# A change to a kernel

A Trainium2 kernel in raw Bass. Each change is traced through the code before it is run; then its result is given, and at the end why.

## The inputs

The reference program's inputs, by name, type and shape:

~~~text
x: float32 [8, 512, 256]
ctx_1024: float32 [8, 1601, 256]
L0_attn_Wq: float32 [256, 256]
L0_attn_bq: float32 [256]
L0_attn_Wk: float32 [256, 256]
L0_attn_bk: float32 [256]
L0_attn_Wv: float32 [256, 256]
L0_attn_bv: float32 [256]
L0_attn_Wo: float32 [256, 256]
L0_attn_bo: float32 [256]
L0_attn_rel_k: float32 [41, 16]
L0_attn_rel_v: float32 [41, 16]
L0_xattn_wq: float32 [256, 1024]
L0_xattn_wk: float32 [256, 1024]
L0_xattn_wv: float32 [256, 1024]
L0_xattn_wo: float32 [1024, 256]
L0_xattn_bo: float32 [256]
L0_xattn_w1: float32 [256, 1024]
L0_xattn_b1: float32 [1024]
L0_xattn_w2: float32 [1024, 256]
L0_xattn_b2: float32 [256]
L0_xattn_ln1_g: float32 [256]
L0_xattn_ln1_b: float32 [256]
L0_xattn_ln2_g: float32 [256]
L0_xattn_ln2_b: float32 [256]
L0_ffn_w_gate: float32 [704, 256]
L0_ffn_w_up: float32 [704, 256]
L0_ffn_w_down: float32 [256, 704]
~~~

## The kernel

This version passes the check below. Parts that the changes do not touch are left out, as marked.

~~~python
import numpy as np
NB, S, E, H, HD = 8, 512, 256, 16, 16
T = S // 128
MAX_REL = 20
VD = HD + 1
EV = H * VD
BAND = 2 * MAX_REL
NREL = BAND + 1
PAD = MAX_REL
ROW = PAD + S + PAD
WIN = 128 + BAND
FAR = 128 + MAX_REL
NFAR = S - FAR
WP = WIN + NFAR
# ... lines 15 to 24 left out
FF = 704
NFF = (FF + 127) // 128
FLAST = FF - (NFF - 1) * 128
QB = 16
EPS = 1e-5
HG = 4
NG = H // HG
GR = 88
NGR = FF // GR
BIG = 3.0e38
BINADE, TO_ROUND = 0x40800000, 0x0B400000
ROUND = 1.5 * 2.0 ** 22
UNDER = 2.0 ** -24 - 1.0
ARENA = 26976
HC = H // 2
TAB0 = HC * NREL + 5 * 4 * VD + EV + 2 * E
START_MEMSETS = 3
# ... lines 42 to 48 stand in the diff
MP = NM // PASSES
FIRST = -6
MBANKS = (2, 3, 4, 5)
LOADS = ((0, 1), (1, 4), (4, 8), (8, 12), (12, 13))
EQ = HG * 128
SLOTS_AT = {("band", 0): (-6, -5), ("band", 1): (-4,), ("band", 2): (-3,), ("band", 3): (-2,),
            ("wo", 0): (-1,), ("wo", 1): (0,), ("wo", 2): (1,), ("wo", 3): (2,), "ln": (3, 4, 5, 6),
            ("x", -1): (7, 8, 9), ("x", 0): (10, 11, 12), ("x", 1): (13, 14), ("x", 2): (15, 16), ("x", 3): (17, 18),
            "yn": (19, 20, 21), ("h", 1): (22,), ("h", 3): (23,), ("h", 5): (24,), ("h", 7): (25,)}
SLOTS_Q = (0, 0, 0, 1, 1, 1, 2, 2)
NORM_AT = 5
LOADS_K = ((0, 3), (3, 6), (6, 8))
OWN = {"dve_start": 60, "dve_prep": 8, "dve_norm": 2, "dve_scale": 1, "dve_attn": 8, "dve_tail": 63,
       "pool_tail": 4}
def build(nc, bass, mybir, d, out):
# ... lines 64 to 68 left out
    with ctx:
# ... lines 70 to 72 left out
        def sem(name, start=1):
            made = ctx.enter_context(nc.semaphore(name))
            starts.append((made, start))
            return made
# ... lines 77 to 90 left out
        wgT, wuT, wdT = sb("wgT", [128, 2, FF]), sb("wuT", [128, 2, FF]), sb("wdT", [128, NFF, E])
# ... lines 92 to 99 left out
        am, qsc, qrc = (sb(n, [128, 2, FF // QB]) for n in ("am", "qsc", "qrc"))
# ... lines 101 to 103 left out
        arena = sb("arena", [128, ARENA])
        used = [0]
        def carve(n, shape, at=None):
            lo = used[0] if at is None else at
            used[0] = lo + n
            assert used[0] <= ARENA, used[0]
            v = arena[:, lo:lo + n]
            if len(shape) == 2:
                return v.rearrange("p (a b) -> p a b", a=shape[0])
            if len(shape) == 3:
                return v.rearrange("p (a b c) -> p a b c", a=shape[0], b=shape[1])
            return v
# ... lines 116 to 118 left out
        vcur_at = used[0]
        Vcur = carve(T * EV, (T, H, VD))
        ot_at = used[0]
        OT = carve(T * 512, (T, 512))
        far_at = used[0]
        Kfar = carve(H * NFAR // 2, (H * NFAR // 2,)).bitcast(bf16).rearrange("p (h s) -> p h s", h=H)
        band_at = used[0]
        Pband = carve(T * H * BAND, (T, H, BAND))
        only_attn = band_at + T * H * NREL + T * H
        Wz = carve(NFAR + 2 * HG * WP, (NFAR + 2 * HG * WP,), only_attn)
        Wn = Wz[:, NFAR:].rearrange("p (j c) -> p j c", c=WP)
# ... lines 130 to 137 left out
        ctx_at = used[0]
# ... lines 139 to 143 left out
        qparts, kparts = (carve(PARTS * 512, (PARTS * 512,), PARTS * 512 * i).bitcast(bf16)
                          .rearrange("p (i c s) -> p i c s", i=PARTS, c=2) for i in range(2))
        xnT, xn = carve(1024, (2, 512)), carve(1024, (T, E))
        assert used[0] <= H * S // 2 + H * 64
        QT, KT = (carve(1024, (2, S), ot_at + 1024 * i) for i in range(2))
        assert used[0] <= far_at
# ... lines 150 to 157 left out
        hT = carve(4096, (NF, 512), far_at)
        yr = carve(1024, (T, E))
        assert used[0] <= only_attn
        zf = carve(1024, (T, E), vcur_at)
        xq = zf
        gs = carve(2 * FF, (2, FF), only_attn)
        xqT = carve(1024, (2, 512))
        qv, qe = (carve(2 * FF, (2, FF)) for _ in range(2))
# ... lines 166 to 179 stand in the diff
        qw = carve(2 * FF, (2, FF))
        rel0 = carve(TAB0, (TAB0,))
        PS = ctx.enter_context(nc.psum_tensor("PS", [128, 8 * 512], f32))
        def bank(i, lo=0, hi=512, parts=128):
            return PS[0:parts, i * 512 + lo:i * 512 + hi]
        bias_scr, prob_scr, q_scr, k_scr, far_scr = d["bias_scr"], d["prob_scr"], d["q_scr"], d["k_scr"], d["far_scr"]
        waits_alone = sem("waits_alone")
        consts_loaded = sem("consts_loaded")
# ... lines 188 to 220 left out
        vcur_ready = sem("vcur_ready")
# ... lines 222 to 225 left out
        eb_stored = [sem(f"eb_stored{g}") for g in range(NG)]
# ... lines 227 to 240 left out
        gt_psum = sem("gt_psum")
        gt_act = sem("gt_act")
        gt_dve = sem("gt_dve")
        kvt_psum = sem("kvt_psum")
        kvt_ready = sem("kvt_ready")
        m_psum = sem("m_psum")
        m_act = sem("m_act")
        part0_ready = sem("part0_ready")
# ... lines 249 to 254 stand in the diff
        scores_ready = sem("scores_ready")
        scores_biased = sem("scores_biased")
        margins_zero = sem("margins_zero")
        far_ready = sem("far_ready")
        far_part = sem("far_part")
        win_loaded = [sem("win_loaded0"), sem("win_loaded1")]
        probs_ready = sem("probs_ready")
        p_stored = [sem("p_stored0"), sem("p_stored1")]
# ... lines 263 to 301 left out
        quant_v = sem("quant_v")
# ... lines 303 to 306 left out
        xqT_psum = sem("xqT_psum")
        xqT_ready = sem("xqT_ready")
        gu_psum = sem("gu_psum")
        silu_ready = sem("silu_ready")
# ... lines 311 to 313 left out
        dn_psum = sem("dn_psum")
        out_ready = sem("out_ready")
        out_stored = sem("out_stored")
        class Steps:
# ... lines 318 to 324 left out
            def close(self):
                assert self.n == OWN[self.name], (self.name, self.n)
# ... lines 327 to 332 left out
        def norm_stats(eng, st, srcs, var, lo=0, have_stats=False):
            hi = lo + len(srcs)
            for i, x in zip(range(lo, hi), srcs):
# ... lines 336 to 339 left out
            for i in range(lo, hi):
                st(eng.bn_aggr(mv[:, i, :], bnst[:, i, :]))
            eng.wait_ge(st.sem, st.all())
            eng.tensor_scalar(rstd[:, lo:hi], mv[:, lo:hi, 1], EPS, None, ALU.add).then_inc(var, 1)
        def norm_apply(eng, srcs, outs, done, inv, turn, lo=0):
            eng.wait_ge(inv, turn + 1)
            for i, (x, y) in enumerate(zip(srcs, outs)):
                eng.tensor_scalar(y, x, mv[:, lo + i, 0:1], rstd[:, lo + i:lo + i + 1], ALU.subtract, ALU.mult).then_inc(done, 1)
# ... lines 348 to 364 left out
        def quant_divide(eng, X, p, parts, n):
            eng.tensor_tensor(qv[0:parts, p, 0:n].rearrange("p (b c) -> p b c", c=QB),
                              X.rearrange("p (b c) -> p b c", c=QB), bcast(qrc[0:parts, p, 0:n // QB], QB),
                              ALU.mult).then_inc(quant_v, 1)
        def quant_round(eng, st, p, parts, n, k):
            v, e, q = qv[0:parts, p, 0:n], qe[0:parts, p, 0:n], qc[0:parts, p, 0:n]
            eng.wait_ge(quant_v, k + 2)
            st(eng.tensor_scalar(e.bitcast(i32), v.bitcast(i32), BINADE, TO_ROUND, ALU.bitwise_and, ALU.bitwise_or))
            eng.wait_ge(st.sem, st.all())
            st(eng.scalar_tensor_tensor(v, e, ROUND, v, ALU.max, ALU.add))
# ... lines 375 to 381 left out
        wjobs = [("g", GR, 2 * E, i) for i in range(NGR // 2)] + [("u", GR, 2 * E, i) for i in range(NGR // 2)] \
            + [("d", 128, FF, i) for i in range(2)]
        NQ0 = len(wjobs)
        XQ = 2
        NXQ = T // XQ
        TROOTS = 3 + NXQ
        QPB = NXQ + T
# ... lines 389 to 403 left out
        def all_slots(slot, nb):
            for i in range(FIRST, CSTEPS):
                slot(nb, i)
# ... lines 407 to 413 left out
        def _(sp):
# ... lines 415 to 430 left out
            def load_ctx(nb):
                for k, (lo, hi) in enumerate(LOADS):
                    if hi < CT:
                        src = d["ctx"][ds(nb, 1), lo * 128:hi * 128, :].rearrange("o (k p) e -> p (o k) e", p=128)
                        sp.dma_start(cn[:, lo:hi, :], src).then_inc(ctx_loaded[k], 16)
                    else:
                        src = d["ctx"][ds(nb, 1), lo * 128:CTX, :].rearrange("o p e -> (o p) e")
                        sp.dma_start(cn[0:CLAST, lo, :], src).then_inc(ctx_loaded[k], 16)
# ... lines 439 to 442 left out
            def load_q(nb, t, g):
                sp.dma_start(Qp[:, g * HG:(g + 1) * HG, :],
                             q_scr[:, g * HG:(g + 1) * HG, t * 128:(t + 1) * 128]).then_inc(q_loaded[g], 16)
            def heads_out(dst, slot, c):
                return dst[slot * HD:(slot + 1) * HD, c * HC:(c + 1) * HC, :].rearrange("d h s -> h d s")
            def store_eb(nb, t, g):
                sp.wait_ge(eb_ready, NG * (T * nb + t) + g + 2)
                sp.sem_inc(waits_alone, 1)
                sp.dma_start(bias_scr[t, g * HG:(g + 1) * HG].rearrange("h (p r) -> p h r", r=SKEW)[:, :, BAND:BAND + 128],
                             Eb[:, eb_slot(t, g), :, :]).then_inc(eb_stored[g], 16)
            def load_window(nb, t, g):
                m = (nb * T + t) * NG + g
# ... lines 455 to 462 left out
            def first_window(nb, g, done):
                sp.wait_ge(bias_stored, 16 * T * (nb + 1) + 1)
                sp.sem_inc(waits_alone, 1)
                sp.wait_ge(done, NQ0 + nb * QPB + 1)
                sp.sem_inc(waits_alone, 1)
                load_window(nb, 0, g)
            def prepare(nb):
# ... lines 470 to 472 left out
                sp.sem_inc(waits_alone, 1)
                for i in range(PARTS):
                    for c in range(2):
                        sp.dma_start(heads_out(k_scr, i, c), kparts[:, i, c, :]).then_inc(parts_stored, 16)
                sp.wait_ge(far_ready, 3 * (nb + 1) + 1)
                sp.sem_inc(waits_alone, 1)
                sp.wait_ge(far_part, 2 * (nb + 1) + 1)
# ... lines 480 to 493 stand in the diff
                sp.sem_inc(waits_alone, 1)
                for lo, hi in LOADS_K:
# ... lines 496 to 511 stand in the diff
                    sp.sem_inc(waits_alone, 1)
                    sp.dma_start(prob_scr[t, g * HG:(g + 1) * HG, 0:128 * WIN].rearrange("h (p r) -> p h r", r=WIN),
                                 P[:, (g % 2) * HG:(g % 2 + 1) * HG, t * 128:t * 128 + WIN]).then_inc(p_stored[g % 2], 16)
                def load_band(t, g):
                    sp.wait_ge(p_stored[g % 2], 16 * ((b * T + t) * 2 + g // 2 + 1) + 1)
                    sp.sem_inc(waits_alone, 1)
                    sp.dma_start(Pband[:, t, g * HG:(g + 1) * HG, :],
                                 prob_scr[t, g * HG:(g + 1) * HG, :].rearrange("h (p r) -> p h r", r=SKEW)[:, :, 0:BAND]).then_inc(band_loaded[t], 16)
                def attn_tile(t, last):
                    for g in range(NG):
                        if g + 2 < NG:
                            load_window(b, t, g + 2)
                        elif not last:
                            load_window(b, t + 1, g + 2 - NG)
                        if not last:
# ... lines 527 to 529 left out
                            store_eb(b, t + 1, g)
# ... lines 531 to 533 left out
                    load_band(t, NG - 1)
                for t in range(T):
                    attn_tile(t, t == T - 1)
                sp.wait_ge(pv_done, T * NG * (b + 1) + 1)
                sp.sem_inc(waits_alone, 1)
                sp.wait_ge(mass_ready, T * NG * (b + 1) + 1)
# ... lines 540 to 544 left out
                prepare(b + 1)
                def store_out(t):
                    sp.wait_ge(out_ready, T * b + t + 2)
                    sp.sem_inc(waits_alone, 1)
                    sp.dma_start(out[ds(b, 1), t * 128:(t + 1) * 128, :].rearrange("o p e -> (o p) e"),
                                 yout[:, t, :]).then_inc(out_stored, 16)
                store_out(0)
                first_window(b + 1, 0, quant_v)
# ... lines 553 to 558 stand in the diff
            for k in range(2):
                sp.wait_ge(win_loaded[k], 16 * (T * 2 * NB + 1) + 1)
            for g in range(NG):
                sp.wait_ge(q_loaded[g], 16 * (T * NB + 1) + 1)
        @block.gpsimd
        def _(pool):
            pool.memset(mhalf[:], -0.5).then_inc(setup_pool, 1)
            pool.memset(zeros[:], 0.0).then_inc(setup_pool, 1)
            pool.memset(arena[:, 0:H * SKEW], 0.0).then_inc(setup_pool, 1)
            pool.wait_ge(consts_loaded, 16 * 11 + 1)
            for k, (kind, parts, n, i) in enumerate(wjobs):
# ... lines 570 to 574 left out
            def slot(nb, s):
# ... lines 576 to 582 left out
            def add_bo(nb):
                pool.wait_ge(xn_ready, T * (nb + 1) + 1)
                pool.sem_inc(waits_alone, 1)
                pool.tensor_tensor(xin[:], xin[:], rows[:, V_BO:V_BO + 1, :].broadcast_to([128, T, E]), ALU.add)\
                    .then_inc(xb_ready, 1)
            def far_edge(nb, t, g):
                if t == 0 and g == 0:
                    pool.wait_ge(r_act, 2 * T * (nb + 1) + 1)
                    pool.sem_inc(waits_alone, 1)
                if t:
                    pool.wait_ge(eb_stored[(g + 2) % NG], 16 * (T * nb + t + (1 if g >= 2 else 0)) + 1)
                    pool.sem_inc(waits_alone, 1)
                pool.tensor_tensor(Eb[:, eb_slot(t, g), :, :], tail_mask[:].unsqueeze(1).broadcast_to([128, HG, 128]),
                                   bcast(Rb[:, t, g * HG:(g + 1) * HG, BAND], 128), ALU.mult).then_inc(eb_ready, 1)
            def key_rest(nb):
                pool.wait_ge(far_ready, 3 * nb + 2)
                pool.sem_inc(waits_alone, 1)
                pool.wait_ge(part0_ready, 2 * nb + 2)
                pool.sem_inc(waits_alone, 1)
                pool.tensor_tensor(Krest[:], KT[:], kparts[:, 0], ALU.subtract).then_inc(rest_ready, 1)
            def far_rest(nb):
                pool.wait_ge(far_part, 2 * nb + 2)
                pool.sem_inc(waits_alone, 1)
                pool.tensor_tensor(KfarT, KfarT, farparts[0], ALU.subtract).then_inc(far_ready, 1)
            def query_rest(nb):
                pool.wait_ge(part0_ready, 2 * nb + 3)
                pool.sem_inc(waits_alone, 1)
                pool.tensor_tensor(Qrest, QT[:], qparts[:, 0], ALU.subtract).then_inc(rest_ready, 1)
            def last_part(nb, i):
                parts, rest = ((kparts, Krest), (qparts, Qrest))[i]
                pool.wait_ge(part1_ready, 2 * nb + i + 2)
                pool.sem_inc(waits_alone, 1)
                pool.tensor_tensor(parts[:, 2], rest, parts[:, 1], ALU.subtract).then_inc(part2_ready, 1)
            def last_far(nb):
                pool.wait_ge(far_part, 2 * nb + 3)
                pool.sem_inc(waits_alone, 1)
                pool.wait_ge(m2_psum, T * nb + 1)
                pool.sem_inc(waits_alone, 1)
                pool.tensor_tensor(farparts[2], KfarT, farparts[1], ALU.subtract).then_inc(far_ready, 1)
            def margins(g):
# ... lines 623 to 629 stand in the diff
                pool.wait_ge(v_ready, 2 * (nb + 1) + 1)
                pool.sem_inc(waits_alone, 1)
                pool.memset(Vcur[:, :, :, HD:VD].rearrange("p t h o -> p (t h) o"), 1.0).then_inc(vcur_ready, 1)
                pool.tensor_copy(Vcur[:, 0, :, 0:HD], V[:, 0, :].rearrange("p (h d) -> p h d", d=HD)).then_inc(vcur_ready, 1)
                for t in range(1, T):
                    pool.tensor_tensor(Vcur[:, t, :, 0:HD], V[:, t, :].rearrange("p (h d) -> p h d", d=HD),
                                       rows[:, V_EDGE, :].rearrange("p (h d) -> p h d", d=HD), ALU.add).then_inc(vcur_ready, 1)
            all_slots(slot, 0)
            root(pool, rstd[:, 0:T], x_var, x_rstd, 1)
            add_bo(0)
            key_rest(0)
            far_rest(0)
            last_part(0, 0)
            last_far(0)
            query_rest(0)
            last_part(0, 1)
            for g in range(NG):
                far_edge(0, 0, g)
# ... lines 648 to 662 stand in the diff
                    pool.sem_inc(waits_alone, 1)
                    pool.tensor_tensor(prod[:], P[:, (g % 2) * HG:(g % 2 + 1) * HG, t * 128 + BAND:t * 128 + BAND + 128],
                                       mass_mask[:].unsqueeze(1).broadcast_to([128, HG, 128]), ALU.mult).then_inc(mass_mul, 1)
                for t in range(T):
                    for g in range(NG):
                        if t + 1 < T:
                            far_edge(b, t + 1, g)
                        edge_mass(t, g)
# ... lines 671 to 680 left out
                for t in range(T):
                    pool.wait_ge(qx_ready, T * b + t + 2)
                    pool.sem_inc(waits_alone, 1)
                    pool.tensor_tensor(yr[:, t, :], Qx[:, t, :], rows[:, V_XBO, :], ALU.add).then_inc(y_res, 1)
# ... lines 685 to 689 left out
                for t in range(T):
                    pool.wait_ge(y_ready, T * b + t + 2)
                    pool.sem_inc(waits_alone, 1)
                    st(pool.tensor_tensor(yr[:, t, :], y[:, t, :], rows[:, V_XB2, :], ALU.add))
                    pool.wait_ge(st.sem, st.all())
                    pool.sem_inc(waits_alone, 1)
                    pool.tensor_tensor(yr[:, t, :], yr[:, t, :], xin[:, t, :], ALU.add).then_inc(y2_res, 1)
# ... lines 697 to 701 left out
                def finish_xq(i):
                    quant_finish(pool, xq[:, XQ * i:XQ * (i + 1), :].rearrange("p a b -> p (a b)"), i % 2, 128, XQ * E,
                                 NQ0 + b * QPB + i)
                def divide(t):
                    pool.wait_ge(quant_s, T * b + t + 2)
                    pool.sem_inc(waits_alone, 1)
                    quant_divide(pool, gs[:, t % 2, :], t % 2, 128, FF)
                def finish(t):
                    quant_finish(pool, qc[:, t % 2, :], t % 2, 128, FF, NQ0 + b * QPB + NXQ + t)
# ... lines 711 to 719 left out
                query_rest(b + 1)
                divide(0)
                last_part(b + 1, 1)
                finish_xq(1)
                divide(1)
                finish(0)
                divide(2)
                far_edge(b + 1, 0, 0)
# ... lines 728 to 747 stand in the diff
            def evac_g(nb, p):
                act.wait_ge(cg_done, cstep(nb, (p + 1) * CT - 1))
                act.activation(Gs[:, p * MP:p * MP + 2, :].rearrange("p a b -> p (a b)"), bank(4), ACT.Copy).then_inc(g_act, 1)
            def slot(nb, s):
                j = s + 3
                if 0 <= j < CSTEPS:
                    n = crows(j % CT)
                    act.wait_ge(ck_psum, cstep(nb, j))
# ... lines 756 to 787 left out
            def key_part0(nb):
                act.wait_ge(kT_ready, 2 * (nb + 1) + 1)
                act.activation(kparts[:, 0], KT[:], ACT.Copy).then_inc(part0_ready, 1)
            def far_part0(nb):
                act.wait_ge(far_ready, 3 * nb + 2)
                act.activation(farparts[0], KfarT, ACT.Copy).then_inc(far_part, 1)
# ... lines 794 to 796 left out
            def far_part1(nb):
                act.wait_ge(far_ready, 3 * nb + 3)
                act.activation(farparts[1], KfarT, ACT.Copy).then_inc(far_part, 1)
# ... lines 800 to 803 left out
            def query_part0(nb):
                act.wait_ge(qT_ready, 2 * (nb + 1) + 1)
                act.activation(qparts[:, 0], QT[:], ACT.Copy).then_inc(part0_ready, 1)
            def query_part1(nb):
                act.wait_ge(rest_ready, 2 * nb + 3)
                act.activation(qparts[:, 1], Qrest, ACT.Copy).then_inc(part1_ready, 1)
# ... lines 810 to 819 left out
            def store_band(nb, t):
                act.wait_ge(r_act, 2 * (T * nb + t + 1) + 1)
                act.dma_start(bias_scr[t].rearrange("h (p r) -> p h r", r=SKEW)[:, :, 0:BAND],
                              Rb[:, t, :, 0:BAND]).then_inc(bias_stored, 16)
            all_slots(slot, 0)
# ... lines 825 to 836 left out
            query_part1(0)
            for t in range(T):
                copy_r(0, t)
            for t in range(T):
                store_band(0, t)
            with act.Fori(0, NB) as b:
                def slots(at):
                    for s in SLOTS_AT[at]:
                        slot(b + 1, s)
                def exps(t, h):
                    g, j = divmod(h, HG)
                    tile = b * T + t
                    u, m = tile * H + h, tile * NG + g
# ... lines 850 to 858 left out
                def evac(t, h):
                    m, j = (b * T + t) * NG + h // HG, h % HG
# ... lines 861 to 863 left out
                def attn_act(t, last):
                    for h in range(H):
# ... lines 866 to 869 left out
                        if t == 0 and h == HG - 1:
                            act.wait_ge(out_stored, 16 * T * b + 1)
                        if h % HG != DVE_EVAC:
                            evac(t, h)
                    act.wait_ge(pv_done, (b * T + t + 1) * NG + 1)
                    if t >= 2:
                        act.wait_ge(eb_stored[t], 16 * T * (b + 1) + 1)
                    if not last:
                        act.activation(Vcur[:, t + 1, :, 0:HD], V[:, t + 1, :].rearrange("p (h d) -> p h d", d=HD), ACT.Copy)\
# ... lines 879 to 919 left out
                    act.wait_ge(h_psum, NF * b + f + 2)
                    act.activation(hT[:, f, :], bank(f % 4), ACT.Gelu, bias=cols[:, 4 + f:5 + f]).then_inc(h_ready, 1)
                    if f % 2:
                        slots(("h", f))
                evac_g(b + 1, 1)
                def copy_xq(i):
                    act.wait_ge(xqT_psum, NXQ * b + i + 2)
                    act.activation(xqT[:, :, XQ * i * 128:XQ * (i + 1) * 128],
                                   bank(3 * (i + 1)).rearrange("p (c t) -> p c t", c=2), ACT.Copy).then_inc(xqT_ready, 1)
                def silu(t):
                    act.wait_ge(gu_psum, T * b + t + 2)
                    g0 = (t % 2) * 3 * 512
# ... lines 932 to 939 stand in the diff
                    act.activation(hqT[:, t % 2, 4, :], bank(7, 0, 128), ACT.Copy).then_inc(ht_ready, 1)
                    act.activation(hqT[0:FLAST, t % 2, 5, :], bank(7, 128, 256, FLAST), ACT.Copy).then_inc(ht_ready, 1)
                copy_xn(b + 1)
                copy_key(b + 1)
                copy_gt(b + 1)
                key_part0(b + 1)
                far_part0(b + 1)
                key_part1(b + 1)
                far_part1(b + 1)
                copy_m(b + 1)
                copy_query(b + 1)
# ... lines 951 to 971 stand in the diff
        @block.vector
        def _(dve):
            st = Steps(dve_start, "dve_start")
            dve.wait_ge(consts_loaded, 16 * 11 + 1)
            dve.sem_inc(waits_alone, 1)
            dve.tensor_tensor(cols[:, C_FAR:C_FAR + 1], cols[:, C_FAR:C_FAR + 1], cols[:, C_FAR + 1:C_FAR + 2], ALU.subtract)\
                .then_inc(tables_ready, 1)
            o = HC * NREL
# ... lines 980 to 986 left out
            dve.tensor_tensor(rows[:, V_BV, :], rows[:, V_BV, :], rel0[:, o + EV:o + EV + E], ALU.add).then_inc(tables_ready, 1)
# ... lines 988 to 1000 left out
            for k, (kind, parts, n, i) in enumerate(wjobs):
# ... lines 1002 to 1024 left out
            def slot(nb, s):
                i = s - FIRST
                if i < CT:
                    n, p = crows(i), i % 2
                    st = Steps(dve_norm, "dve_norm", nb * CT + i)
                    k = [k for k, (lo, hi) in enumerate(LOADS) if lo <= i < hi][0]
# ... lines 1031 to 1036 left out
                    dve.tensor_scalar(crs[0:n, p:p + 1], cmv[0:n, p, 1:2], EPS, None, ALU.add).then_inc(c_var, 1)
                    st.close()
                j = s + 2
                if 0 <= j < CSTEPS:
# ... lines 1041 to 1043 left out
                    st(dve.tensor_reduce(css[0:n, j % 2, :], csq[0:n, j % 2, :].rearrange("p (h c) -> p h c", c=XD), AX.X, ALU.add))
# ... lines 1045 to 1048 left out
                if 0 <= i < CT:
# ... lines 1050 to 1057 left out
                    dve.scalar_tensor_tensor(x, x, crs[0:n, p:p + 1], rows[0:n, V_B1, :], ALU.mult, ALU.add)\
# ... lines 1059 to 1074 left out
                    dve.tensor_tensor(KVT[:, 4 * j:4 * j + 4, :], bank(4 + j).rearrange("p (a b) -> p a b", a=4),
                                      pair_mask[:].unsqueeze(1).broadcast_to([128, 4, 128]), ALU.mult).then_inc(kvt_ready, 1)
            def far_keys(nb):
                dve.wait_ge(kT_ready, 2 * (nb + 1) + 1)
                dve.tensor_scalar(KfarT, KT[:, :, FAR:S], cols[:, C_FAR:C_FAR + 1], None, ALU.add).then_inc(far_ready, 1)
            all_slots(slot, 0)
            evac_g(0, 1)
            norm_x(0)
# ... lines 1083 to 1089 stand in the diff
                def bias(t, h):
                    g, j = divmod(h, HG)
                    tile = b * T + t
                    u = tile * H + h
                    at = NFAR + ((g % 2) * HG + j) * WP + PAD - t * 128
                    if j == 0:
                        dve.wait_ge(win_loaded[g % 2], 16 * (tile * 2 + g // 2 + 1) + 1)
                    dve.wait_ge(scores_ready, u + 2)
                    dve.sem_inc(waits_alone, 1)
                    dve.tensor_tensor_reduce(out=bank(j), in0=bank(j), in1=Wz[:, at:at + S], scale=-0.25, scalar=BIG,
                                             op0=ALU.add, op1=ALU.min, accum_out=nmax[:, j:j + 1]).then_inc(scores_biased, 1)
                def evac(t, h):
                    m, j = (b * T + t) * NG + h // HG, h % HG
# ... lines 1103 to 1105 left out
                def edge_sum(t, g):
                    m = (b * T + t) * NG + g
                    dve.wait_ge(mass_mul, m + 2)
                    dve.tensor_reduce(mass[:, t, g * HG:(g + 1) * HG], prod, AX.X, ALU.add).then_inc(mass_ready, 1)
# ... lines 1110 to 1132 left out
                def combine(t):
                    dve.wait_ge(f_psum, T * b + t + 2)
                    summed = bank(2 + t % 2, 0, EV).rearrange("p (h c) -> p h c", c=VD)
                    st(dve.reciprocal(rl[:, t, :], summed[:, :, HD]))
                    dve.wait_ge(st.sem, st.all())
                    st(dve.tensor_tensor(Oraw[:, t, :].rearrange("p (h c) -> p h c", c=HD), summed[:, :, 0:HD], bcast(rl[:, t, :], HD),
                                         ALU.mult))
                    dve.wait_ge(st.sem, st.all())
                    dve.tensor_tensor(Oraw[:, t, :], Oraw[:, t, :], rows[:, V_BV, :], ALU.add).then_inc(attn_ready, 1)
# ... lines 1142 to 1148 left out
                for t in range(T):
                    dve.wait_ge(wo_psum, T * b + t + 2)
                    dve.wait_ge(xb_ready, b + 2)
                    dve.tensor_tensor(xin[:, t, :], xin[:, t, :], bank(2 + t % 2, 0, E), ALU.add).then_inc(x1_ready, 1)
# ... lines 1153 to 1163 left out
                dve.tensor_scalar(rstd[:, 0:T], mv[:, 0:T, 1], EPS, None, ALU.add).then_inc(t_var, 1)
# ... lines 1165 to 1168 left out
                dve.tensor_scalar(rstd2[:], mv[:, 0:T, 1], EPS, None, ALU.add).then_inc(t_var, 1)
# ... lines 1170 to 1180 left out
                dve.tensor_scalar(QnT[:, 1, :], bank(1), cols[:, C_G1 + 1:C_G1 + 2], cols[:, C_B1 + 1:C_B1 + 2], ALU.mult, ALU.add).then_inc(qnT_ready, 1)
                def sum_q(t):
                    p = t % 2
                    dve.wait_ge(sq_ready, T * b + t + 2)
                    st(dve.tensor_reduce(ss[:, p, :], sq.rearrange("p (h c) -> p h c", c=XD), AX.X, ALU.add))
# ... lines 1186 to 1198 left out
                for t in range(T):
# ... lines 1200 to 1210 left out
                    dve.tensor_tensor(y[:, t, :], yr[:, t, :], bank(7, 256, 512), ALU.add).then_inc(y_ready, 1)
# ... lines 1212 to 1218 left out
                dve.tensor_scalar(rstd[:, 0:T], mv[:, 0:T, 1], EPS, None, ALU.add).then_inc(t_var, 1)
# ... lines 1220 to 1225 left out
                dve.tensor_scalar(ynT[:, 1, :], bank(3), cols[:, C_G2 + 1:C_G2 + 2], cols[:, C_B2 + 1:C_B2 + 2], ALU.mult, ALU.add).then_inc(ynT_ready, 1)
# ... lines 1227 to 1230 left out
                def add_x2(t):
                    dve.wait_ge(m2_psum, T * b + t + 2)
                    dve.wait_ge(y2_res, T * b + t + 2)
                    dve.tensor_tensor(x2[:, t, :], yr[:, t, :], bank(t % 2, 0, E), ALU.add).then_inc(x2_ready, 1)
                def stats_x2(i):
                    dve.wait_ge(x2_ready, T * b + XQ * (i + 1) + 1)
                    norm_stats(dve, st, [x2[:, t, :] for t in range(XQ * i, XQ * (i + 1))], t_var, XQ * i)
                def scale_xq(i):
                    some = range(XQ * i, XQ * (i + 1))
                    norm_apply(dve, [x2[:, t, :] for t in some], [zf[:, t, :] for t in some], zf_ready, t_rstd,
                               TROOTS * b + 4 + i, XQ * i)
                    dve.wait_ge(zf_ready, T * b + XQ * (i + 1) + 1)
                    quant_scale(dve, st, zf[:, XQ * i:XQ * (i + 1), :].rearrange("p a b -> p (a b)"), i % 2, 128, XQ * E,
                                NQ0 + b * QPB + i)
                def count_xq(i):
                    quant_round(dve, st, i, 128, XQ * E, NQ0 + b * QPB + i)
                def gate_h(t):
                    g0 = (t % 2) * 3 * 512
                    dve.wait_ge(silu_ready, T * b + t + 2)
                    dve.tensor_tensor(gs[:, t % 2, :], gs[:, t % 2, :], PS[:, g0 + FF:g0 + 2 * FF], ALU.mult).then_inc(hh_ready, 1)
                    dve.wait_ge(hh_ready, T * b + t + 2)
                    quant_scale(dve, st, gs[:, t % 2, :], t % 2, 128, FF, NQ0 + b * QPB + NXQ + t, divide=False)
                def count_h(t):
# ... lines 1254 to 1262 stand in the diff
                stats_x2(0)
                copy_gt(b + 1)
                far_keys(b + 1)
                scale_xq(0)
                add_x2(2)
                mask_kv(b + 1)
                count_xq(0)
                add_x2(3)
                stats_x2(1)
                scale_xq(1)
                gate_h(0)
                count_xq(1)
                gate_h(1)
                count_h(0)
                gate_h(2)
# ... lines 1278 to 1289 stand in the diff
                return pe.matmul(o, l, r, start=start, stop=stop, **kw)
            def tr(o, i):
                return pe.transpose(o, i, ident[0:i.shape[0], 0:i.shape[0]])
            pe.wait_ge(consts_loaded, 16 * 11 + 1)
            pe.sem_inc(waits_alone, 1)
            for k, (kind, parts, n, i) in enumerate(wjobs):
                pe.wait_ge(quant_out, 2 + k + 2)
                if k:
                    pe.wait_ge(qwT_ready, 2 * k + 1)
                if kind == "d":
                    for c in range(NFF):
                        w = min(128, FF - c * 128)
# ... lines 1302 to 1307 left out
            pe.wait_ge(qwT_ready, 2 * NQ0 + 1)
# ... lines 1309 to 1313 left out
            def slot(nb, s):
# ... lines 1315 to 1401 left out
            all_slots(slot, 0)
# ... lines 1403 to 1407 left out
            project_query(0)
            project_v(0)
            for t in range(T):
                relative(0, t)
            with pe.Fori(0, NB) as b:
                def slots(at):
                    for s in SLOTS_AT[at]:
                        slot(b + 1, s)
# ... lines 1416 to 1423 stand in the diff
                    u = (b * T + t) * H + h
                    near = min(t * 128 + FAR, S)
                    if j == 0:
                        pe.wait_ge(q_loaded[g], 16 * (b * T + t + 1) + 1)
                    if t or g:
                        pe.wait_ge(probs_ready, u - HG + 2)
                    i = mm(bank(j, 0, near), Qp[:, h, :], Kp[:, h, 0:near], True, True)
                    if near < S:
                        i = mm(bank(j, near, S), Qp[:, h, :], Kfar[:, h, near - FAR:NFAR], True, True)
                    i.then_inc(scores_ready, 1)
                def transpose_probs(t, h):
                    tile = b * T + t
                    g, j = divmod(h, HG)
                    m = tile * NG + g
                    pe.wait_ge(probs_ready, tile * H + h + 2)
                    if j == 3:
                        pe.wait_ge(pt_copied[1], m + 2)
                    else:
                        pe.wait_ge(pt_copied[0], 3 * m + (0, 2, 1)[j] - 2 + 3)
                    for k in range(T):
                        i = tr(bank(TBANKS[j], k * 128, (k + 1) * 128),
                               P[:, g % 2 * HG + j, PAD + k * 128:PAD + (k + 1) * 128])
                    i.then_inc(transposed, 1)
                def weigh(t, g):
# ... lines 1448 to 1453 stand in the diff
                    for k in range(T):
                        for j in range(HG):
                            h = g * HG + j
                            i = mm(PS[32 * j:32 * j + VD, 6 * 512 + g * 128:6 * 512 + (g + 1) * 128],
                                   Vcur[:, k, h, :], PTs[:, j, k * 128:(k + 1) * 128],
                                   g == 0 and k == 0, True, skip_group_check=True)
                    i.then_inc(pv_done, 1)
                def attn_pe(t, last):
                    for g in range(NG):
# ... lines 1463 to 1471 left out
                    weigh(t, NG - 1)
# ... lines 1473 to 1478 left out
                def transpose_band(t):
                    pe.wait_ge(fa_act, T * b + t + 1)
                    pe.wait_ge(fa_dve, 2 * (T * b + t) + 1)
                    pe.wait_ge(band_loaded[t], 16 * NG * (b + 1) + 1)
                    pe.wait_ge(mass_ready, (T * b + t + 1) * NG + 1)
# ... lines 1484 to 1489 left out
                def weigh_band(t):
# ... lines 1491 to 1496 left out
                    for g in range(NG):
# ... lines 1498 to 1584 left out
                def transpose_xq(i):
                    pe.wait_ge(quant_out, 2 + NQ0 + b * QPB + i + 2)
# ... lines 1587 to 1593 left out
                    ins.then_inc(xqT_psum, 1)
                def gate_up(t):
                    if t == 0:
                        pe.wait_ge(x2_ready, T * (b + 1) + 1)
                    if t == 1:
                        pe.wait_ge(v_ready, 2 * (b + 2) + 1)
                    if t >= 2:
                        pe.wait_ge(hh_ready, T * b + t)
                    pe.wait_ge(xqT_ready, NXQ * b + t // XQ + 2)
                    g0 = (t % 2) * 3 * 512
                    for w, o, lo, hi in ((wgT, 0, 0, 512), (wgT, 0, 512, FF), (wuT, FF, 0, 1024 - FF), (wuT, FF, 1024 - FF, FF)):
                        for c in range(2):
                            i = mm(PS[:, g0 + o + lo:g0 + o + hi], xqT[:, c, t * 128:(t + 1) * 128], w[:, c, lo:hi], c == 0, c == 1)
                    i.then_inc(gu_psum, 1)
                def down(t):
                    pe.wait_ge(quant_out, 2 + NQ0 + b * QPB + NXQ + t + 2)
                    if t == 0:
                        pe.wait_ge(r_act, 2 * T * (b + 2) + 1)
                    for c in range(NFF):
                        w = min(128, FF - c * 128)
                        i = tr(bank(6 + c // 4, (c % 4) * 128, (c % 4 + 1) * 128, w), qc[:, t % 2, c * 128:c * 128 + w])
                    i.then_inc(ht_psum, 1)
                    pe.wait_ge(ht_ready, 3 * (T * b + t + 1) + 1)
                    if t == 0:
                        pe.wait_ge(hh_ready, T * b + 4)
                    if t >= 2:
                        pe.wait_ge(out_ready, T * b + t)
                    for c in range(NFF):
                        w = min(128, FF - c * 128)
                        i = mm(bank(t % 2, 0, E), hqT[0:w, t % 2, c, :], wdT[0:w, c, :], c == 0, c == NFF - 1)
                    i.then_inc(dn_psum, 1)
# ... lines 1625 to 1632 left out
                context_out(b + 1)
                project_query(b + 1)
                transpose_xq(0)
                gate_up(0)
                project_v(b + 1)
                relative(b + 1, 0)
                gate_up(1)
                relative(b + 1, 1)
# ... lines 1641 to 1650 stand in the diff
    f = np.float32
    def halves(w):
        return np.ascontiguousarray(w.reshape(-1, 128, w.shape[1]).transpose(1, 0, 2))
    d = {"x": np.concatenate([a["x"], np.zeros((1, S, E), f)]), "ctx": np.concatenate([a["ctx_1024"], np.zeros((1, CTX, E), f)])}
    d["wq"], d["wk"] = halves(a["L0_attn_Wq"].T), halves(a["L0_attn_Wk"].T)
    d["wv"], d["wo"] = halves(a["L0_attn_Wv"].T), halves(a["L0_attn_Wo"].T)
    d["cwq"], d["cwk"], d["cwv"] = (halves(a["L0_xattn_" + n]) for n in ("wq", "wk", "wv"))
    d["cwo"], d["w1"], d["w2"] = (halves(a["L0_xattn_" + n]) for n in ("wo", "w1", "w2"))
# ... lines 1659 to 1665 left out
    d["cols"] = np.concatenate([a["L0_attn_bq"].reshape(2, 128).T, a["L0_attn_bk"].reshape(2, 128).T,
                                a["L0_xattn_b1"].reshape(8, 128).T]
                               + [a["L0_xattn_" + n].reshape(2, 128).T for n in ("ln1_g", "ln1_b", "ln2_g", "ln2_b")]
                               + [np.tile(rk[r], 128 // HD)[:, None] for r in (BAND, 0)], axis=1)
    def tables(kt, vt):
        bk = np.zeros((128, HC, NREL), f)
        for j in range(HC):
            bk[j * HD:(j + 1) * HD, j, :] = kt.T
        bv = np.zeros((H, BAND, H, VD), f)
        br = np.zeros((H, H, VD), f)
        for h in range(H):
            bv[h, :, h, 0:HD] = vt[0:BAND]
            br[h, h, 0:HD] = vt[BAND]
# ... lines 1679 to 1700 left out
def kernel(**inputs):
# ... lines 1702 to 1710 left out
    d["q_scr"] = nc.dram_tensor("q_scr", [len(SLOTS_Q) * HD, H, S], mybir.dt.bfloat16, kind="Internal").ap()
    d["k_scr"] = nc.dram_tensor("k_scr", [PARTS * HD, H, S], mybir.dt.bfloat16, kind="Internal").ap()
    d["far_scr"] = nc.dram_tensor("far_scr", [PARTS * HD, H, NFAR], mybir.dt.bfloat16, kind="Internal").ap()
    out = nc.dram_tensor("out", [NB, S, E], mybir.dt.float32, kind="ExternalOutput").ap()
# ... lines 1715 to 1717 left out
~~~

## The check

Each version is built for the chip and then run in the instruction-level simulator with its race detector on. The run must end, and the outputs must be finite and agree with the reference within bounds. A version can fail by a data race, a semaphore race, a deadlock, NaN or inf, wrong values, a read of memory that it has not written, or a refusal by the build. The simulator fills memory that was never written with NaN and refuses most reads of bytes that still belong to an earlier tile. The race detector takes semaphore waits and drains, with what follows from them, as order. Queue order serves between TensorE's matmuls and transposes, except in the row-tile case below; on another engine it does not order a compute instruction's write after an earlier compute instruction's read, whatever the distance. It also counts as data races, when nothing orders them, two engines on one PSUM bank and 32-partition quadrant, reads included; two matmuls from different row tiles of one tiling mode into one bank and quadrant; and two Pool instructions in which different Q7 cores both read or both write the same 16 partitions, the cores being counted from each operand's start partition. A wait on an engine's compute instruction covers its earlier compute instructions. Most reads of SBUF or PSUM bytes last written under another tensor's name are refused, padding included.

## Change 1, to the kernel above

~~~diff
--- before.py
+++ after.py
@@ -42,7 +42,7 @@
 PARTS = 3
 TBANKS = (4, 5, 7, 5)
 DVE_EVAC = 1
-STORES = 4 * PARTS + 16
+STORES = 2 * PARTS + 16
 PASSES = 2
 CSTEPS = PASSES * CT
 HALF = INNER // PASSES
@@ -166,14 +166,14 @@
         gt_at = used[0]
         used[0] += 2 * 2 * FF
         qc = carve(2 * FF, (2, FF))
-        hq_at = used[0]
         hqT = carve(2 * NFF * 128, (2, NFF, 128))
         x2 = carve(1024, (T, E))
         yout = x2
         GT = [carve(1024, (NM, 128), gt_at), xn.rearrange("p t e -> p (t e)").rearrange("p (m c) -> p m c", c=128)]
-        KfarT = carve(2 * NFAR, (2, NFAR), hq_at)
+        KfarT = carve(2 * NFAR, (2, NFAR), gt_at + 1024)
         farparts = [carve(NFAR, (NFAR,), at).bitcast(bf16).rearrange("p (c s) -> p c s", c=2)
                     for at in (used[0], used[0] + NFAR, far_at)]
+        assert 1024 + 4 * NFAR <= 4 * FF
         raw_wg = carve(NGR * E, (NGR, E), H * SKEW)
         raw_wu = carve(NGR * E, (NGR, E))
         raw_wd = carve(2 * FF, (2, FF))
@@ -249,6 +249,7 @@
         rest_ready = sem("rest_ready")
         part1_ready = sem("part1_ready")
         part2_ready = sem("part2_ready")
+        far_stored = sem("far_stored")
         parts_stored = sem("parts_stored")
         k_loaded = sem("k_loaded")
         q_loaded = [sem(f"q_loaded{g}") for g in range(NG)]
@@ -480,14 +481,25 @@
                 sp.sem_inc(waits_alone, 1)
                 for i in range(PARTS):
                     for c in range(2):
-                        sp.dma_start(heads_out(far_scr, i, c), farparts[i][:, c, :]).then_inc(parts_stored, 16)
+                        sp.dma_start(heads_out(far_scr, i, c), farparts[i][:, c, :]).then_inc(far_stored, 16)
+                def store_q(part):
+                    for slot in range(len(SLOTS_Q)):
+                        if SLOTS_Q[slot] == part:
+                            for c in range(2):
+                                sp.dma_start(heads_out(q_scr, slot, c), qparts[:, part, c, :]).then_inc(parts_stored, 16)
+                sp.wait_ge(part0_ready, 2 * (nb + 1) + 1)
+                sp.sem_inc(waits_alone, 1)
+                store_q(0)
+                sp.wait_ge(far_stored, 16 * 2 * PARTS * (nb + 1) + 1)
+                sp.sem_inc(waits_alone, 1)
+                for lo, hi in LOADS_K:
+                    sp.dma_start(Kfar[lo * HD:hi * HD, :, :], far_scr[0:(hi - lo) * HD]).then_inc(k_loaded, 16)
                 sp.wait_ge(part1_ready, 2 * (nb + 1) + 1)
                 sp.sem_inc(waits_alone, 1)
+                store_q(1)
                 sp.wait_ge(part2_ready, 2 * (nb + 1) + 1)
                 sp.sem_inc(waits_alone, 1)
-                for slot, part in enumerate(SLOTS_Q):
-                    for c in range(2):
-                        sp.dma_start(heads_out(q_scr, slot, c), qparts[:, part, c, :]).then_inc(parts_stored, 16)
+                store_q(2)
                 sp.wait_ge(parts_stored, 16 * STORES * (nb + 1) + 1)
                 sp.sem_inc(waits_alone, 1)
                 sp.wait_ge(v_psum, 2 * (nb + 1) + 1)
@@ -496,16 +508,16 @@
                     sp.dma_start(Kp[lo * HD:hi * HD, :, :], k_scr[0:(hi - lo) * HD]).then_inc(k_loaded, 16)
                 for g in range(NG):
                     load_q(nb, 0, g)
-                for lo, hi in LOADS_K:
-                    sp.dma_start(Kfar[lo * HD:hi * HD, :, :], far_scr[0:(hi - lo) * HD]).then_inc(k_loaded, 16)
-                for g in range(NG):
-                    store_eb(nb, 0, g)
+                store_eb(nb, 0, 0)
+                store_eb(nb, 0, 1)
             sp.wait_ge(qwT_ready, 2 * NQ0 + 1)
             sp.dma_start(xin[:], d["x"][0].rearrange("(t p) e -> p t e", p=128)).then_inc(x_loaded, 16)
             load_ctx(0)
             prepare(0)
             first_window(0, 0, quant_v)
             first_window(0, 1, quant_c)
+            store_eb(0, 0, 2)
+            store_eb(0, 0, 3)
             with sp.Fori(0, NB) as b:
                 def store_probs(t, g):
                     sp.wait_ge(probs_ready, (b * T + t) * H + (g + 1) * HG + 1)
@@ -553,6 +565,8 @@
                 store_out(1)
                 store_out(2)
                 first_window(b + 1, 1, quant_c)
+                store_eb(b + 1, 0, 2)
+                store_eb(b + 1, 0, 3)
                 store_out(3)
             sp.wait_ge(out_stored, 16 * T * NB + 1)
             sp.wait_ge(k_loaded, 16 * 2 * len(LOADS_K) * (NB + 1) + 1)
@@ -623,7 +637,9 @@
                 if g == 0:
                     pool.memset(Wz[:, 0:NFAR], 0.0).then_inc(margins_zero, 1)
                 pool.memset(Wn[:, g * HG:(g + 1) * HG, WIN:WP], 0.0).then_inc(margins_zero, 1)
-            def pads():
+            def pads(nb):
+                pool.wait_ge(far_stored, 16 * 2 * PARTS * (nb + 1) + 1)
+                pool.sem_inc(waits_alone, 1)
                 pool.memset(P[:, :, 0:PAD], 0.0).then_inc(setup_pool, 1)
                 pool.memset(P[:, :, PAD + S:ROW], 0.0).then_inc(setup_pool, 1)
             def values(nb):
@@ -648,15 +664,16 @@
             values(0)
             margins(0)
             margins(1)
-            pads()
+            pads(0)
             with pool.Fori(0, NB) as b:
                 def slots(at):
                     for s in SLOTS_AT[at]:
                         slot(b + 1, s)
-                pool.wait_ge(out_stored, 16 * T * b + 1)
-                pool.sem_inc(waits_alone, 1)
                 def edge_mass(t, g):
                     m = (b * T + t) * NG + g
+                    if t == 0 and g == 0:
+                        pool.wait_ge(out_stored, 16 * T * b + 1)
+                        pool.sem_inc(waits_alone, 1)
                     pool.wait_ge(probs_ready, (m + 1) * HG + 1)
                     pool.sem_inc(waits_alone, 1)
                     pool.wait_ge(mass_ready, m + 1)
@@ -728,20 +745,20 @@
                 far_edge(b + 1, 0, 1)
                 finish(1)
                 divide(3)
-                far_edge(b + 1, 0, 2)
-                far_edge(b + 1, 0, 3)
-                pool.wait_ge(xqT_psum, NXQ * (b + 1) + 1)
-                pool.sem_inc(waits_alone, 1)
-                values(b + 1)
                 finish(2)
                 pool.wait_ge(quant_v, NQ0 + (b + 1) * QPB + 1)
                 pool.sem_inc(waits_alone, 1)
                 margins(0)
                 finish(3)
                 margins(1)
+                far_edge(b + 1, 0, 2)
+                far_edge(b + 1, 0, 3)
                 pool.wait_ge(ht_psum, T * (b + 1) + 1)
                 pool.sem_inc(waits_alone, 1)
-                pads()
+                pads(b + 1)
+                pool.wait_ge(xqT_psum, NXQ * (b + 1) + 1)
+                pool.sem_inc(waits_alone, 1)
+                values(b + 1)
                 st.close()
         @block.scalar
         def _(act):
@@ -932,8 +949,6 @@
                     act.activation(gs[:, t % 2, :], PS[:, g0:g0 + FF], ACT.Silu).then_inc(silu_ready, 1)
                 def copy_hq(t):
                     act.wait_ge(ht_psum, T * b + t + 2)
-                    if t == 0:
-                        act.wait_ge(parts_stored, 16 * STORES * (b + 2) + 1)
                     if t >= 2:
                         act.wait_ge(dn_psum, T * b + t - 1 + 1)
                     act.activation(hqT[:, t % 2, 0:4, :].rearrange("p a b -> p (a b)"), bank(6), ACT.Copy).then_inc(ht_ready, 1)
@@ -951,21 +966,21 @@
                 copy_xq(0)
                 query_part0(b + 1)
                 silu(0)
+                query_part1(b + 1)
                 copy_v(b + 1)
                 copy_r(b + 1, 0)
-                query_part1(b + 1)
+                silu(1)
                 store_band(b + 1, 0)
-                silu(1)
                 copy_r(b + 1, 1)
                 copy_xq(1)
+                silu(2)
                 store_band(b + 1, 1)
-                silu(2)
                 copy_r(b + 1, 2)
+                silu(3)
+                store_band(b + 1, 2)
                 copy_r(b + 1, 3)
-                store_band(b + 1, 2)
+                copy_hq(0)
                 store_band(b + 1, 3)
-                copy_hq(0)
-                silu(3)
                 copy_hq(1)
                 copy_hq(2)
                 copy_hq(3)
@@ -1083,7 +1098,10 @@
             copy_gt(0)
             far_keys(0)
             mask_kv(0)
-            with dve.Fori(0, NB) as b:
+            def add_out(b, t):
+                dve.wait_ge(dn_psum, T * b + t + 2)
+                dve.tensor_tensor(yout[:, t, :], x2[:, t, :], bank(t % 2, 0, E), ALU.add).then_inc(out_ready, 1)
+            def batch(b):
                 def slots(at):
                     for s in SLOTS_AT[at]:
                         slot(b + 1, s)
@@ -1254,9 +1272,6 @@
                     if t >= 2:
                         dve.wait_ge(ht_psum, T * b + t)
                     quant_round(dve, st, t % 2, 128, FF, NQ0 + b * QPB + NXQ + t)
-                def add_out(t):
-                    dve.wait_ge(dn_psum, T * b + t + 2)
-                    dve.tensor_tensor(yout[:, t, :], x2[:, t, :], bank(t % 2, 0, E), ALU.add).then_inc(out_ready, 1)
                 evac_g(b + 1, 1)
                 add_x2(0)
                 add_x2(1)
@@ -1278,12 +1293,17 @@
                 count_h(1)
                 gate_h(3)
                 count_h(2)
-                add_out(0)
                 count_h(3)
-                add_out(1)
-                add_out(2)
-                add_out(3)
+                add_out(b, 0)
+                add_out(b, 1)
                 st.close()
+            batch(0)
+            with dve.Fori(0, NB - 1) as b:
+                add_out(b, 2)
+                add_out(b, 3)
+                batch(b + 1)
+            add_out(NB - 1, 2)
+            add_out(NB - 1, 3)
         @block.tensor
         def _(pe):
             def mm(o, l, r, start, stop, **kw):
@@ -1416,8 +1436,6 @@
                 pe.wait_ge(out_ready, T * b + 1)
                 pe.sem_inc(waits_alone, 1)
                 pe.wait_ge(r_act, 2 * T * (b + 1) + 1)
-                pe.wait_ge(vcur_ready, (T + 1) * (b + 1) + 1)
-                pe.sem_inc(waits_alone, 1)
                 pe.wait_ge(k_loaded, 16 * 2 * len(LOADS_K) * (b + 1) + 1)
                 def scores(t, h):
                     g, j = divmod(h, HG)
@@ -1448,6 +1466,9 @@
                     tile = b * T + t
                     pe.wait_ge(pt_copied[0], 3 * (tile * NG + g + 1) + 3)
                     pe.wait_ge(pt_copied[1], tile * NG + g + 2)
+                    if t == 0 and g == 0:
+                        pe.wait_ge(vcur_ready, (T + 1) * (b + 1) + 1)
+                        pe.sem_inc(waits_alone, 1)
                     if g == 0:
                         pe.wait_ge(o_evac, tile + 1)
                         pe.wait_ge(vcur_moved, b * (T - 1) + t + 1)
@@ -1641,10 +1662,9 @@
                 transpose_xq(1)
                 gate_up(2)
                 relative(b + 1, 2)
+                gate_up(3)
                 relative(b + 1, 3)
-                down(0)
-                gate_up(3)
-                for t in range(1, T):
+                for t in range(T):
                     down(t)
 def _arrange(inputs):
     a = {k: np.asarray(v) for k, v in inputs.items()}
~~~

### Trace

1. The hunks in order.
- STORES goes from 28 to 22.
- KfarT moves from `hq_at` to `gt_at + 1024`, with farparts[0] and farparts[1] behind it; an assert is added.
- The semaphore far_stored is added.
- SP: far stores count on far_stored; query stores are split by part; the Kfar load is earlier; store_eb for g 2 and 3 is later.
- Pool: pads gets a far_stored wait; the out_stored wait moves into edge_mass(0,0); in the tail, far_edge(b+1,0,2..3), pads and values are reordered.
- Act: copy_hq(0) loses its parts_stored wait; query_part1, silu, store_band and copy_r are reordered.
- DVE: the body becomes batch(b), with one batch peeled; add_out 2 and 3 cross the loop edge.
- PE: the vcur_ready wait moves to weigh(0,0); gate_up(3) and relative(3) come before down(0).

2. Layout. NFAR = 512 - 148 = 364. KfarT is 728 words at gt+1024..1752, farparts[0] ends at 2116 and farparts[1] at 2480. The reserve is `2 * 2 * FF` = 2816, so the assert 1024 + 1456 = 2480 holds. GT[0] covers 0..1024, so it is disjoint. The tuple using `used[0]` is evaluated before the inner carves. raw_wg is carved at an explicit place, so nothing later shifts.

3. What else lives there? From only_attn: gs 1408, xqT 1024, qv and qe 1408 each, so gt starts at 5248, qc at 8064, hqT at 9472 and x2 at 11008. Wz is 364 + 8*532 = 4620. If P (8*552 = 4416) follows it, P is 4620..9036 and overlies the whole gt region; P's carve is left out. Can pads erase farparts? `pool.wait_ge(far_stored, 16 * 2 * PARTS * (nb + 1) + 1)` asks 97 for nb=0 and 193 for nb=1; six stores give 1+96 and then 193. Those stores follow far_ready and far_part, whose increments end the reads of KfarT. Closed.

4. Can far_keys(b+1) overwrite P while attention still reads it? PE waits mass_ready and band_loaded before the band work; load_band waits p_stored, so the P stores are done; mass_ready follows the Pool product; PE's own transposes are earlier. kT_ready comes far behind that work. No P read remains open. The exps of the next batch come after scores, and scores follow `k_loaded`, which needs the far loads and so the far stores.

5. Kfar load, now earlier. Kfar is 16*364/2 = 2912 words at far_at; it overlies farparts[2] and hT (4096), but not yr behind hT. The load waits far_stored, which covers farparts[2]. hT's last reader is the second MLP matmul; `pool.wait_ge(m2_psum, T * nb + 1)` in last_far, with nb=b+1, asks for all four tiles of batch b, and SP inherits it through far_ready. Far_scr's previous readers counted on k_loaded, which PE waited for. Closed.

6. Counts. parts_stored gets 6 key stores plus 8 slots times 2 = 22 = STORES. SLOTS_Q holds parts 0, 1 and 2 three, three and two times, so no slot is lost. k_loaded still gets 6*16 = 96 per batch; PE asks 97 at b=0 and 769 at b=7; the final SP wait asks 865 after nine prepares. store_q(0) waits part0_ready 2(nb+1)+1, key and query both. Part 1 and part 2 keep their waits. Kp's load still waits for all 22 stores and v_psum. Far_stored at nb+1 rises only after Pool's last_far(nb+1), so it cannot meet the older pads wait.

7. The wait removed from copy_hq(0): it kept hqT off the old KfarT and farparts (728+728 = 1456 words inside 1536). None of them is there now; hqT's earlier attention contents are ordered through ht_psum on PE. Closed.

8. Does the late store_eb break a window? first_window loads g 0 and 1, whose stores are issued in prepare. Groups 2 and 3 load in attn_tile, after SP issues their stores; load_window's own waits are left out. SP waits eb_ready for all four groups before attention, so band loads also follow the late far_edge reads of Rb. far_edge(1,0) waits eb_stored[2] for the (0,2) store, which is issued before the loop. Closed as far as printed.

9. The out_stored move on Pool: only far_edge(b,1,0) now precedes it. That writes an Eb slot guarded by eb_stored[2]. The slot map is left out, but that wait indicates reuse of the (0,2) slot, already written in the tail without out_stored. The prod write stays behind the wait, and Act keeps its own at h = 3.

10. PE without vcur_ready before scores. Scores read Qp, Kp and Kfar only. Vcur's first reader is weigh(0,0), with `pe.wait_ge(vcur_ready, (T + 1) * (b + 1) + 1)` directly before it; 5 increments per values call match. Act writes Vcur[:, 1] only after pv_done. values itself waits xqT_psum before covering zf, and v_ready for V. Do P's pads lose a guard? values used to precede pads, so vcur_ready never covered them; the old guard lies in left-out lines, and the new order only adds cover.

11. DVE peel. Batch 0, then seven trips run batch 1..7, each preceded by add_out(b, 2) and (b, 3) of the batch before; the tail handles NB-1. That is 8*4 add_outs in order. They use no st step, so OWN stays 63. PE's scores overwrite banks 0 and 1 only after `out_ready, T * b + 1`, which covers the delayed reads.

12. Deadlock hunt. add_out(0) now follows count_h(3). count_h(3) needs ht_psum T*b+3, down(1)'s transposes, and divide(3). down(2) waits out_ready T*b+2 only after its own transposes, and count_h(3) does not need down(2). Pool runs divide(3), finish(2), finish(3) without out_ready. SP's store_out(2) waits for add_out(2) at the next DVE trip, which needs down(2) alone. No cycle.

13. PE and Act reorder. gate_up(3) waits hh_ready T*b+3, meaning gate_h(1) is done, so banks 3 to 5 are free. Act does copy_r(2), silu(3), copy_r(3); PE does relative(2), gate_up(3), relative(3). They match. down(0) waits all r_act, and copy_r(3) precedes copy_hq(0). down(0) into bank 0 waits hh_ready T*b+4, after gate_h(2). silu(3) over gs[1] needs divide(1); its wait is left out, and Pool reaches divide(1) through last_part, fed by the earlier query_part1. query_part1 waits query_rest, which stands before divide(0) and needs query_part0, ahead of it on Act. No cycle.

14. Weighing. No printed line gives a fault. The riskiest new access is the far data in the gt region under P, with the early Kfar load over hT; the far_stored waits and last_far's m2_psum wait close both. Left-out parts (Eb slots, silu's wait, the pad guard, the total of semaphores) leave some doubt. The forecast is a pass.

Verdict before the run: it passes the check (chance of passing: 81 in 100).

### Result

The version failed with a data race.

~~~text
RaceCondition: Single-core race (core 0)
WRITE(arena) without proper synchronization with prior op READ(arena) which is Pool instruction #179, but this WRITE is only synchronized with Pool instructions through #178.
Prior Instruction I-1845 :  PL TensorTensor out=[dt.float32@arena_set+18016:[[26976, 128], [1, 704]]] in=[dt.float32@arena_set+15584:[[26976, 128], [1, 704]], dt.float32@qrc_set+44:[[88, 128], [1, 44], [0, 16]]] op=AluOpType.mult  update:S[quant_v]++1
Current Instruction I-3403 : ACT Activation wait:S[gu_psum]>=R[Activation_tmp_3014] out=[dt.float32@arena_set+15584:[[26976, 128], [1, 704]]] in=[dt.float32@PS_set+1536:[[4096, 128], [1, 704]], 0, 1, 0] func=ActivationFunctionType.Silu  update:S[silu_ready]++1
~~~

## Trying a fix

The write is Act's `silu(3)` (source PS+1536, odd t) into `gs[:, 1, :]` at 15584; the read is Pool's #179, `divide(1)`, into `qv[:, 1, :]` at 18016. Step 13 names the pair but supposes a left-out wait: `silu` waits only `gu_psum`. Formerly `copy_hq(0)` stood before `silu(3)`; its `ht_psum` wait came through `down(0)` from `finish(0)`, behind `divide(1)`. The line moving `silu(3)` ahead removed that order. `gate_up(3)` brings `hh_ready` from `gate_h(1)`, and `xqT_ready` reaches only `finish_xq(1)`, just before `divide(1)`. `silu(2)` keeps its order, since `divide(0)` precedes `finish_xq(1)`. A repair must put `divide(1)` before `silu(3)`. A `quant_v` wait there keeps the new order and leaves PE free; `divide(1)` brings it to NQ0 + b * QPB + NXQ + 3.

~~~diff
--- before.py
+++ after.py
@@ -947,4 +947,6 @@
                     act.wait_ge(gu_psum, T * b + t + 2)
                     g0 = (t % 2) * 3 * 512
+                    if t == 3:
+                        act.wait_ge(quant_v, NQ0 + b * QPB + NXQ + t)
                     act.activation(gs[:, t % 2, :], PS[:, g0:g0 + FF], ACT.Silu).then_inc(silu_ready, 1)
                 def copy_hq(t):
~~~

The wait counts `divide(1)`, whose own `quant_s` wait likely also covers DVE's reads of the same half of `gs`. No cycle appears: `divide(1)` needs `silu(0)`, `silu(1)`, `query_part1` and `gate_h(1)`, all fed before `silu(3)`. Later `quant_v` increments follow the counted ones, as with the wait in `quant_round`. The main risk is another order formerly lent by the old sequence and hidden in left-out lines, around the late stores or the loop edge; a pass is likelier. Chance of passing: 80 in 100.

The patched version passed the check.

The run confirms that ordering `divide(1)` before `silu(3)` closes the race; the patched version was not run on a chip. The patch cures the fault and adds one wait, giving up any overlap of `silu(3)` and Act's work behind it with `divide(1)`. "The line moving `silu(3)` ahead removed that order" is only half: the move of `gate_up(3)` ahead of `down(0)` was needed too. That `quant_s` covers DVE's reads rests on left-out lines.

## Why change 1 failed

The deciding rule is the check's: between two engines only waits and drains, with what follows from them, count as order. Before the change this pair was ordered by two paths. Besides the `copy_hq(0)` path on Act, PE ran `down(0)` before `gate_up(3)`, so `gu_psum` itself carried the `quant_out` order. Either path alone would have carried the order; the two moves together lost both. The Trainium skill's overview calls unsynced access by independent engines a real hazard, so a chip could overwrite gs before Pool has read it; not run there.

The trace in hindsight. Step 13 reached the exact place and let it go: "silu(3) over gs[1] needs divide(1); its wait is left out, and Pool reaches divide(1) through last_part". The wait is not left out. `silu` is printed whole: `act.wait_ge(gu_psum, T * b + t + 2)`, the `g0` line and the activation. That Pool will reach `divide(1)` answers the deadlock question, not whether it has finished reading.

Following `gu_psum` back through `gate_up(3)`, and then comparing with the old order on both Act and PE, would have shown that nothing was left. Step 14's "No printed line gives a fault" is therefore false. It also listed "silu's wait" among unseen parts and ranked the far data as the riskiest access, although the reordered `silu(3)` was the open one; the patched version passes with the far data untouched. Step 10's "values itself waits xqT_psum" is also false: that wait stands before the call `values(b + 1)`, and `values` itself waits only `v_ready`; its order after the wait holds all the same. The counts in steps 2, 6, 7, 10 and 11 stand on a recount.

To carry over. When a change moves an instruction ahead of another on the same engine, list the waits it used to inherit from the one it passes, do the same on the engine whose semaphore it waits for, and check that each earlier access that conflicts with the moved instruction is still ordered before it by some wait or drain, be it directly or through another engine (between TensorE's matmuls and transposes queue order serves, except in the row-tile case).
